# A change to a kernel

A Trainium2 kernel in raw Bass. Each change is traced through the code before it is run; then its result is given, and at the end why.

## The inputs

From the reference program:

~~~python
kernel_name = 'mk_xattn_ffn_d4_seqx_r8_8037a9'
~~~

The reference program's inputs, by name, type and shape:

~~~text
x: float32 [32, 56, 128]
ctx_768: float32 [32, 1500, 96]
mask_BxS2_bf1: bool [32, 1500]
L0_xattn_Wq: float32 [128, 128]
L0_xattn_bq: float32 [128]
L0_xattn_Wkv: float32 [256, 96]
L0_xattn_bkv: float32 [256]
L0_xattn_Wo: float32 [128, 128]
L0_xattn_bo: float32 [128]
L0_ffn_gate_w: float32 [9, 128]
L0_ffn_dyn_gate_w: float32 [8, 64, 128]
L0_ffn_dyn_up_w: float32 [8, 64, 128]
L0_ffn_dyn_down_w: float32 [8, 128, 64]
L0_ffn_sh_gate_w: float32 [1, 256, 128]
L0_ffn_sh_up_w: float32 [1, 256, 128]
L0_ffn_sh_down_w: float32 [1, 128, 256]
L1_xattn_Wq: float32 [128, 1024]
L1_xattn_Wk: float32 [96, 1024]
L1_xattn_Wv: float32 [96, 1024]
L1_xattn_Wo: float32 [1024, 128]
L1_xattn_bo: float32 [128]
L1_ffn_router_w: float32 [4, 128, 4]
L1_ffn_router_b: float32 [4, 4]
L1_ffn_ln_g: float32 [4, 4, 128]
L1_ffn_ln_b: float32 [4, 4, 128]
L1_ffn_w1: float32 [4, 4, 128, 512]
L1_ffn_b1: float32 [4, 4, 512]
L1_ffn_w2: float32 [4, 4, 512, 128]
L1_ffn_b2: float32 [4, 4, 128]
L2_xattn_Wq: float32 [128, 128]
L2_xattn_Wk: float32 [96, 128]
L2_xattn_Wv: float32 [96, 128]
L2_xattn_Wo: float32 [128, 128]
L2_ffn_Wg: float32 [8, 128]
L2_ffn_W1: float32 [8, 256, 128]
L2_ffn_W2: float32 [8, 256, 128]
L2_ffn_W3: float32 [8, 128, 256]
L3_xattn_Wq: float32 [128, 128]
L3_xattn_bq: float32 [128]
L3_xattn_Wk: float32 [96, 128]
L3_xattn_bk: float32 [128]
L3_xattn_Wv: float32 [96, 128]
L3_xattn_bv: float32 [128]
L3_ffn_weight: float32 [128, 128]
L3_ffn_bias: float32 [128]
~~~

## The kernel

This version passes the check below. Parts that the changes do not touch are left out, as marked.

~~~python
from contextlib import ExitStack
import concourse.bass as bass
from concourse import mybir
F32 = mybir.dt.float32
F32R = mybir.dt.float32r
U8 = mybir.dt.uint8
U32 = mybir.dt.uint32
ALU = mybir.AluOpType
ACT = mybir.ActivationFunctionType
AX = mybir.AxisListType
P = 128
D = 128
B, L = 32, 56
S, C = 1500, 96
T = B * L
NT = T // P
KT, NK = 12, 125
BANKS, BK = 3, 500
GT = KT // BANKS
CR = C + 2
CO = C + 1
PAIR = 2 * L
NP = B // 2
TC = 448
NC = T // TC
BIG = 1.5 * 2.0 ** 127
EPS = 1e-5
HEADS = 16
CAP = 280
ONLY = None
ROUND = 12582912.0
class Stage:
    def __init__(self, nc, ctx, name):
        self.nc, self.ctx, self.name, self.sems = nc, ctx, name, []
        ctx.callback(self.release)
    def release(self):
        if self.sems:
            self.nc.clear_and_free_semaphores(self.sems)
            self.nc.all_engine_barrier()
    def sb(self, name, shape, dt=F32):
        return self.ctx.enter_context(self.nc.sbuf_tensor(f"{self.name}_{name}", shape, dt))
    def ps(self, name, shape):
        return self.ctx.enter_context(self.nc.psum_tensor(f"{self.name}_{name}", shape, F32))
    def sem(self, name):
        self.sems.append(self.nc.alloc_semaphore(f"{self.name}_{name}"))
        return self.sems[-1]
def chain(eng, sem):
    count = [0]
    def link(ins):
        count[0] += 1
        ins.then_inc(sem, 1)
        eng.wait_ge(sem, count[0])
    return link
def constants(nc, g):
    with ExitStack() as ctx:
# ... lines 56 to 59 left out
        def _(dve):
            link = chain(dve, dved)
            link(dve.memset(g.ones[:], 1.0))
            link(dve.memset(g.zeros[:], 0.0))
            link(dve.memset(g.xnt[:, T:T + 2 * PAIR], 0.0))
            link(dve.memset(g.half[:], -0.5))
        @block.gpsimd
        def _(pool):
            pool.memset(g.ident[:], 0.0).then_inc(cleared, 1)
            pool.memset(g.tri[:], 1.0).then_inc(cleared, 1)
            pool.memset(g.hm8[:], 1.0).then_inc(cleared, 1)
            pool.memset(g.hm64[:], 1.0).then_inc(cleared, 1)
            picks = ((g.pick_f0, 12, 64), (g.pick_f1, ME, 128), (g.pick_f2, 8, 256))
            for tile, _, _ in picks:
                pool.memset(tile[:], 1.0).then_inc(cleared, 1)
            pool.iota(g.iota8[:], [[1, 8]], base=0, channel_multiplier=0,
                      allow_small_or_imprecise_dtypes=True).then_inc(cleared, 1)
            pool.wait_ge(cleared, 8)
            pool.affine_select(out=g.ident[:], in_=g.ident[:], compare_op=ALU.not_equal, fill=1.0, base=0,
                               pattern=[[-1, P]], channel_multiplier=1).then_inc(cleared, 1)
            pool.affine_select(out=g.tri[:], in_=g.tri[:], compare_op=ALU.is_ge, fill=0.0, base=0,
                               pattern=[[1, P]], channel_multiplier=-1).then_inc(cleared, 1)
            def band(tile, cols, width, n):
                pool.affine_select(out=tile, in_=tile, compare_op=ALU.is_ge, fill=0.0, base=0,
                                   pattern=[[-width, cols]], channel_multiplier=1).then_inc(cleared, 1)
                pool.wait_ge(cleared, n + 1)
                pool.affine_select(out=tile, in_=tile, compare_op=ALU.is_ge, fill=0.0, base=width - 1,
                                   pattern=[[width, cols]], channel_multiplier=-1).then_inc(cleared, 1)
            band(g.hm8[:], 16, 8, 10)
            band(g.hm64[:], 2, 64, 12)
            for tile, cols, width in picks:
                v = tile[:].rearrange("e (c w) -> e c w", w=width)
                pool.affine_select(out=v, in_=v, compare_op=ALU.is_equal, fill=0.0, base=0,
                                   pattern=[[-1, cols], [0, width]], channel_multiplier=1).then_inc(cleared, 1)
            pool.wait_ge(cleared, 17)
            pool.tensor_copy(g.pick_f0[:, 9 * 64:12 * 64].rearrange("e (c w) -> e c w", w=64),
                             g.pick_f0[:, 8 * 64:9 * 64].rearrange("e (c w) -> e c w", c=1).broadcast_to([9, 3, 64])
                             ).then_inc(cleared, 1)
            pool.wait_ge(cleared, 18)
def context_prep(nc, g, ctx_d, mask_d, ctx_t):
    with ExitStack() as ctx:
# ... lines 101 to 127 left out
            def pair(i, first):
                for h in range(2):
                    pe.wait_ge(loaded[h], 16 * (i + 1))
                    for k in range(BANKS):
                        if not first:
                            pe.wait_ge(kept, 6 * i + 3 * h + k - 5)
                        for q in range(GT):
                            m = pe.transpose(ps[3 * h + k][0:C, q * NK:(q + 1) * NK], nat[:, h, k * GT + q, :],
                                             g.ident[0:NK, 0:NK])
                        m.then_inc(turned, 1)
# ... lines 138 to 141 left out
        def _(dve):
            dve.memset(tr[C:C + 1, :, :], 1.0).then_inc(ones, 1)
            dve.wait_ge(mask_in, 16)
            dve.tensor_scalar(maskf[:].rearrange("b (t p) -> b t p", t=KT),
                              mask8[:].rearrange("b (p t) -> b t p", t=KT), -1.0, None, ALU.add
                              ).then_inc(mask_done, 1)
            dve.wait_ge(mask_done, 1)
            dve.tensor_scalar(maskf[:], maskf[:], BIG, None, ALU.mult).then_inc(mask_done, 1)
            def pair(i, first):
                for h in range(2):
                    for k in range(BANKS):
                        dve.wait_ge(turned, 6 * i + 3 * h + k + 1)
                        if not first and k == 0:
                            dve.wait_ge(stored[h], 16 * i)
                        dve.tensor_copy(tr[0:C, h, k * BK:(k + 1) * BK], ps[3 * h + k][0:C, 0:BK]).then_inc(kept, 1)
# ... lines 157 to 160 left out
        def _(act):
            act.wait_ge(ones, 1)
            with act.Fori(0, NP) as i:
                for h in range(2):
                    act.wait_ge(kept, 6 * i + 3 * h + 3)
                    act.dma_start(ctx_t[bass.ds(2 * i + h, 1), 0:CO, :].rearrange("o r s -> (o r) s"), tr[:, h, :]
                                  ).then_inc(stored[h], 16)
            for h in range(2):
                act.wait_ge(stored[h], 16 * NP)
def renorm(nc, g, name, base, addt=None, scale=None, raw_t=None, norm=True):
    with ExitStack() as ctx:
# ... lines 172 to 181 left out
        def bc(x, a, b):
            return x[:, a:b].rearrange("p (t o) -> p t o", o=1).broadcast_to([P, b - a, D])
        @block.tensor
        def _(pe):
# ... lines 186 to 203 left out
        def _(dve):
            link = chain(dve, dved)
            for n, a, b in groups:
# ... lines 207 to 209 left out
                if addt is not None:
                    dve.wait_ge(turned, n + 1)
                    dve.tensor_tensor(v, v, psa[n][:, 0:b - a, :], ALU.add).then_inc(based, 1)
                    dve.wait_ge(based, n + 1)
                if norm:
                    link(dve.tensor_reduce(mu[:, a:b], v, AX.X, ALU.add))
                    link(dve.tensor_scalar(mu[:, a:b], mu[:, a:b], 1.0 / D, None, ALU.mult))
                    link(dve.tensor_tensor(xc[:, a:b, :], v, bc(mu, a, b), ALU.subtract))
                    link(dve.tensor_tensor(sq[:, a:b, :], xc[:, a:b, :], xc[:, a:b, :], ALU.mult))
                    link(dve.tensor_reduce(var[:, a:b], sq[:, a:b, :], AX.X, ALU.add))
                    dve.tensor_scalar(var[:, a:b], var[:, a:b], 1.0 / D, EPS, ALU.mult, ALU.add).then_inc(varred, 1)
            for n, a, b in groups if norm else ():
                dve.wait_ge(powed, n + 1)
                dve.tensor_tensor(g.xn[:, a:b, :], xc[:, a:b, :], bc(rstd, a, b), ALU.mult).then_inc(normed, 1)
        @block.gpsimd
        def _(pool):
            for n, a, b in groups if norm else ():
                pool.wait_ge(varred, n + 1)
                pool.tensor_tensor(rstd[:, a:b], var[:, a:b], g.half[:, a:b], ALU.pow).then_inc(powed, 1)
        @block.scalar
        def _(act):
            for n, a, b in groups if raw_t is not None else ():
                act.wait_ge(raw_turned, n + 1)
                act.activation(raw_t[:, a * P:b * P].rearrange("p (t c) -> p t c", c=P), psb[n][:, 0:b - a, :],
                               ACT.Copy).then_inc(raw_kept, 1)
            for n, a, b in groups if norm else ():
                act.wait_ge(back, n + 1)
                act.activation(g.xnt[:, a * P:b * P].rearrange("p (t c) -> p t c", c=P), psb[n][:, 0:b - a, :],
                               ACT.Copy).then_inc(kept, 1)
def attention(nc, g, name, ctx_d, ctx_t, heads, kc, scale, loads, turns, masked, q_bias, o_bias, mask_row, vo_direct):
    hc = heads // kc
    with ExitStack() as outer:
        so = Stage(nc, outer, name)
        a_w = so.sb("a", [P, heads, CR])
        vo = so.sb("vo", [CO, heads, D])
        cb = so.sb("cb", [CR, heads])
        ob = so.sb("ob", [P, 1])
        with ExitStack() as ctx:
            st = Stage(nc, ctx, name + "w")
            buf = {n: st.sb(n, shape) for n, shape, _ in loads}
            wkm, wvm = st.sb("wkm", [P, heads, CR]), st.sb("wvm", [P, heads, CO])
            ps = [st.ps(f"ps{n}", [P, 512]) for n in range(8)]
            cleared, loaded, made, kept, mixed = (st.sem(x) for x in ("cleared", "loaded", "made", "kept", "masked"))
            tile = dict(buf, wkm=wkm, wvm=wvm, a=a_w, vo=vo, cb=cb, ob=ob)
            clears = [(tile[n][:], v) for n, v in masked["clear"]]
            if mask_row:
                clears += [(cb[C:CR, :], 1.0), (cb[C:CO, :], 0.0)]
            moves = [(tile[n], f, src) for n, _, ls in loads for f, src in ls]
            moves += [(tile[n], f, src) for n, f, src in masked["direct"]]
# ... lines 259 to 261 left out
            for k in range(kc):
                for h0 in range(0, hc, hg):
                    a, b = k * hc + h0, k * hc + h0 + hg
                    jobs.append((lambda k=k: tile["wq"][:, k, :], lambda a=a, b=b: wkm[:, a:b, :], D, hg * CR,
                                 lambda a=a, b=b: a_w[:, a:b, :], scale))
            if q_bias:
                for h in range(heads):
                    jobs.append((lambda h=h: wkm[:, h, :], lambda: tile["bq"][:, 0:1], CR, 1,
                                 lambda h=h: cb[:, h:h + 1], scale))
            if not vo_direct:
# ... lines 272 to 276 left out
            def _(sp):
                sp.wait_ge(cleared, len(clears))
                for t, f, src in moves:
                    with nc.allow_non_contiguous_dma(reason="biases as columns"):
                        sp.dma_start(f(t), src).then_inc(loaded, 16)
                sp.wait_ge(loaded, 16 * len(moves))
# ... lines 283 to 298 left out
            def _(dve):
# ... lines 300 to 304 left out
                for n, (_, _, rows, cols, dst, sc) in enumerate(jobs):
                    if n == nturn:
                        dve.wait_ge(kept, nturn) if nturn else None
                        dve.wait_ge(loaded, 16 * len(moves))
                        for q, (dst_w, src_w, w) in enumerate(((wkm, "wkT", CR), (wvm, "wvT", CO))):
                            if q == 1 and vo_direct:
                                continue
# ... lines 312 to 315 left out
                            else:
                                m4 = hm[:, 0:hc].rearrange("p (k h c) -> p k h c", k=1, c=1)
                                ins = dve.tensor_tensor(d4, s4.broadcast_to([P, kc, hc, w]),
                                                        m4.broadcast_to([P, kc, hc, w]), ALU.mult)
                            ins.then_inc(mixed, 1)
                    dve.wait_ge(made, n + 1)
# ... lines 322 to 335 left out
        with ExitStack() as ctx:
            st = Stage(nc, ctx, name + "m")
            raw = st.sb("raw", [CR, slots, S])
            cxt = st.sb("cxt", [CR, slots, 2, S], F32R)
            cn = st.sb("cn", [NK, slots, KT, CO])
            q32 = st.sb("q32", [CR, TC])
            qhi, qlo = (st.sb(n, [CR, slots, width if full else P], F32R) for n in ("qhi", "qlo"))
            prob = st.sb("prob", [P, 2, S])
            prob_t = st.sb("prob_t", [NK, 2, KT, P])
# ... lines 345 to 351 left out
            ctxt_in = [st.sem(f"ctxt_in{h}") for h in range(slots)]
            high_made = [st.sem(f"high_made{h}") for h in range(slots)]
            low_made = [st.sem(f"low_made{h}") for h in range(slots)]
            (ones_set, scored, bank_maxed, maxed, exped, turned, kept_dve, kept_act, summed, denned, normed,
# ... lines 356 to 360 left out
            def sequences(u):
                u %= nu
                return [u * slots // nu] if full else [2 * u, 2 * u + 1]
            def first_of(u):
                return not full or u % nu % (nu // 2) == 0
            def used(h):
                return (h + 1) * nu // 2 if full else h // 2 + 1
            peel = -(-4 // nu)
            behind = 1 + 3 // nu
            def steps(eng, step):
                for i in range(peel):
                    for u in range(nu):
                        step(i, u)
                with eng.Fori(peel, ng if full else ng - 1) as i:
                    for u in range(nu):
                        step(i, u)
                if not full:
                    for u in range(nu):
                        step(ng - 1, u)
                for u in range(4):
                    step(ng, u)
            def live(i, u, lag):
                return not isinstance(i, int) or 0 <= nu * i + u - lag < total
            def later(i, u, lag):
                return not isinstance(i, int) or nu * i + u - lag > 0
            def low_part(eng, i, h):
                eng.wait_ge(high_made[h], i + 1)
                eng.tensor_tensor(cxt[:, h, 1, :], raw[:, h, :], cxt[:, h, 0, :].bitcast(F32), ALU.subtract
                                  ).then_inc(low_made[h], 1)
            @block.sync
            def _(sp):
                sp.wait_ge(ones_set, 3)
                def load_turned(i, first):
                    for h in range(slots):
                        if not first:
                            sp.wait_ge(low_made[h], i)
                        sp.dma_start(raw[:, h, :], ctx_t[bass.ds(slots * i + h, 1), :, :].rearrange("o r s -> (o r) s")
                                     ).then_inc(ctxt_in[h], 16)
                def load(i, first):
                    for h in range(slots):
                        if not first:
                            sp.wait_ge(summed, nu * i - nu + used(h))
                        sp.dma_start(cn[:, h, :, 0:C],
                                     ctx_v[:, bass.ds(slots * i + h, 1), :, :].rearrange("p o t c -> p (o t) c")
                                     ).then_inc(ctx_in[h], 16)
                load_turned(0, True)
                load_turned(1, False)
                load(0, True)
                with sp.Fori(1, ng - 1) as i:
                    load_turned(i + 1, False)
                    load(i, False)
                load(ng - 1, False)
                for h in range(slots):
                    sp.wait_ge(ctx_in[h], 16 * ng)
                    sp.wait_ge(ctxt_in[h], 16 * ng)
            @block.gpsimd
            def _(pool):
                def split(i, first):
                    for h in range(slots):
                        if full:
                            pool.wait_ge(ctxt_in[h], 16 * (i + 1))
                            if not first:
                                pool.wait_ge(scored, BANKS * (nu * i - nu + used(h)))
                            pool.tensor_copy(cxt[:, h, 0, :], raw[:, h, :]).then_inc(high_made[h], 1)
                        if full or h % 2:
                            low_part(pool, i, h)
                split(0, True)
                with pool.Fori(1, ng) as i:
                    split(i, False)
            @block.tensor
            def _(pe):
                def queries(i, q):
                    n = nq * i + q
                    if not isinstance(n, int) or n > 0:
                        pe.wait_ge(q_kept, n)
                    if q == 0 and (not isinstance(i, int) or i > behind):
                        pe.wait_ge(out_kept, i - behind)
                    for h in range(hq):
                        m = pe.matmul(ps_q[0:CR, h * tg:(h + 1) * tg], a_w[:, q * hq + h, :],
                                      g.xnt[:, bass.ds(i * tg, tg)], start=True, stop=True)
                    m.then_inc(q_made, 1)
                def scores(i, u):
                    v = nu * i + u
                    for h in sequences(u) if first_of(u) else ():
                        pe.wait_ge(low_made[h], i + 1)
                    if u == 0:
                        pe.wait_ge(q_kept, nq * (i + 1))
                    for k in range(BANKS):
                        if later(i, u, 0):
                            pe.wait_ge(exped, BANKS * (v - 1) + k + 1)
                        keys = slice(k * BK, (k + 1) * BK)
                        for h in sequences(u):
                            at = (slice(u * P - h * width, (u + 1) * P - h * width)) if full else slice(0, P)
                            for part, w in ((qhi, 0), (qhi, 1), (qlo, 0)):
                                m = pe.matmul(ps_s[:, k, 0:BK], part[:, h, at], cxt[:, h, w, keys],
                                              start=(part is qhi and w == 0 and h == sequences(u)[0]),
                                              stop=(part is qlo and h == sequences(u)[-1]))
                        m.then_inc(scored, 1)
                def turn(i, u, k):
                    v = nu * i + u
                    pe.wait_ge(exped, BANKS * v + k + 1)
                    if k < 2:
                        if later(i, u, 0):
                            pe.wait_ge(*((kept_dve, 2 * v) if k == 0 else (kept_act, v)))
                    else:
                        pe.wait_ge(kept_dve, 2 * v + 1)
                    for q in range(GT):
                        t = k * GT + q
                        m = pe.transpose(ps_t[(BANKS * u + k) % 2][0:NK, q * P:(q + 1) * P],
                                         prob[:, u % 2, t * NK:(t + 1) * NK], g.ident[:])
                    m.then_inc(turned, 1)
                def sums(i, u):
                    v = nu * i + u
                    pe.wait_ge(kept_dve, 2 * v + 2)
                    pe.wait_ge(kept_act, v + 1)
                    for h in sequences(u) if first_of(u) else ():
                        pe.wait_ge(ctx_in[h], 16 * (i + 1 + (u // nu)))
                    if later(i, u, 0):
                        pe.wait_ge(normed, v)
# ... lines 480 to 487 left out
                def o_turn(i, u):
                    v = nu * i + u
                    pe.wait_ge(normed, v + 1)
                    if later(i, u, 0):
                        pe.wait_ge(o_kept, v)
                    pe.transpose(ps_r[0:CO, 0:P], on[:, u % 2, :], g.ident[:]).then_inc(o_turned, 1)
                def project(i):
                    pe.wait_ge(o_kept, nu * (i + 1))
                    n = nq * (i + behind + 1)
                    pe.wait_ge(q_kept, min(n, nq * (ng + 1)) if isinstance(i, int) else n)
                    for h in range(heads):
                        m = pe.matmul(ps_q[:, 0:tg], vo[:, h, :], on_t[:, :, h * L:(h + 1) * L],
                                      start=(h == 0), stop=(h == heads - 1))
                    m.then_inc(projected, 1)
# ... lines 502 to 522 left out
            def _(dve):
                def queries(i):
                    for q in range(nq):
                        n = nq * i + q
                        src = ps_q[0:CR, 0:hq * tg].rearrange("p (h b l) -> p b h l", h=hq, b=slots)
                        mid = q32[:, 0:hq * tg].rearrange("p (b h l) -> p b h l", b=slots, h=hq)
                        bias = cb[:, q * hq:(q + 1) * hq].rearrange("p (b h l) -> p b h l", b=1, l=1)
                        dve.wait_ge(q_made, n + 1)
                        dve.tensor_tensor(mid, src, bias.broadcast_to([CR, slots, hq, L]), ALU.add
                                          ).then_inc(q_added, 1)
                        if full:
# ... lines 534 to 547 left out
                def maxima(i, u):
                    s = u % 2
                    v = nu * i + u
                    for k in range(BANKS):
                        dve.wait_ge(scored, BANKS * v + k + 1)
                        dve.tensor_reduce(bank_max[:, s, k:k + 1], ps_s[:, k, 0:BK], AX.X, ALU.max
                                          ).then_inc(bank_maxed, 1)
                    dve.wait_ge(bank_maxed, BANKS * (v + 1))
                    dve.tensor_reduce(neg_max[:, s:s + 1], bank_max[:, s, :], AX.X, ALU.max, negate=True
                                      ).then_inc(maxed, 1)
                def keep(i, u, k):
                    v = nu * i + u
                    dve.wait_ge(turned, BANKS * v + k + 1)
                    if later(i, u, 1):
                        dve.wait_ge(summed, v - 1)
                    dve.tensor_copy(prob_t[:, u % 2, k * GT:(k + 1) * GT, :],
                                    ps_t[(BANKS * u + k) % 2][0:NK, :].rearrange("p (t r) -> p t r", t=GT)
                                    ).then_inc(kept_dve, 1)
                def normalise(i, u):
                    s = u % 2
                    v = nu * i + u
                    dve.wait_ge(summed, v + 1)
                    dve.reciprocal(den[:, s:s + 1], ps_o[:, C:CO]).then_inc(denned, 1)
                    dve.wait_ge(denned, v + 1)
                    if later(i, u, 1):
                        dve.wait_ge(o_turned, v - 1)
                    dve.tensor_scalar(on[:, s, :], ps_o[:, 0:CO], den[:, s:s + 1], None, ALU.mult
                                      ).then_inc(normed, 1)
                def step(i, u):
                    if live(i, u, 0):
                        maxima(i, u)
                    if live(i, u, 1):
                        keep(i, u - 1, 0)
                        keep(i, u - 1, 1)
                    if live(i, u, 0) and u == nu - 1:
                        queries(i + 1)
                    if not full and live(i, u, -nu):
                        low_part(dve, i + 1, 2 * u)
                    if live(i, u, 2):
                        normalise(i, u - 2)
# ... lines 588 to 597 left out
            def _(act):
                def high_part(i, u):
                    for h in sequences(u):
                        act.wait_ge(ctxt_in[h], 16 * (i + 1))
                        act.activation(cxt[:, h, 0, :], raw[:, h, :], ACT.Copy).then_inc(high_made[h], 1)
                def exps(i, u):
                    s = u % 2
                    v = nu * i + u
                    act.wait_ge(maxed, v + 1)
                    if later(i, u, 1):
                        act.wait_ge(turned, BANKS * (v - 1))
                    for k in range(BANKS):
                        act.activation(prob[:, s, k * BK:(k + 1) * BK], ps_s[:, k, 0:BK], ACT.Exp,
                                       bias=neg_max[:, s:s + 1]).then_inc(exped, 1)
                def keep(i, u):
                    v = nu * i + u
                    act.wait_ge(turned, BANKS * (v + 1))
                    if later(i, u, 1):
                        act.wait_ge(summed, v - 1)
                    act.activation(prob_t[:, u % 2, 2 * GT:KT, :],
                                   ps_t[(BANKS * u + 2) % 2][0:NK, :].rearrange("p (t r) -> p t r", t=GT),
                                   ACT.Copy).then_inc(kept_act, 1)
                def o_keep(i, u):
                    v = nu * i + u
                    act.wait_ge(o_turned, v + 1)
                    if u % nu == 0 and (not isinstance(i, int) or v > 0):
                        act.wait_ge(projected, i + u // nu)
                    flat = on_t[:].rearrange("p b c -> p (b c)")
                    act.activation(flat[:, u % nu * P:(u % nu + 1) * P], ps_r[0:CO, 0:P], ACT.Copy
                                   ).then_inc(o_kept, 1)
                def out(i):
                    act.wait_ge(projected, i + 1)
                    act.activation(g.addt[:, bass.ds(i * tg, tg)], ps_q[:, 0:tg], ACT.Identity,
                                   bias=ob[:, 0:1]).then_inc(out_kept, 1)
                def step(i, u):
                    if live(i, u, 0):
                        exps(i, u)
                    if (u - 4) % nu == nu - 1 and live(i, u, 4):
                        out(i + (u - 4) // nu)
                    if live(i, u, 3):
                        o_keep(i, u - 3)
                    if live(i, u, 1):
                        keep(i, u - 1)
                    if not full and live(i, u, -nu):
                        high_part(i + 1, u)
# ... lines 643 to 646 left out
def head_rows(x, part):
    if len(x.shape) == 2:
        return x.rearrange("(h k d) c -> k h d c", h=HEADS, k=2)[part]
    return x.rearrange("(h k d) -> k h d", h=HEADS, k=2)[part]
def col(x):
    return x.rearrange("(p o) -> p o", o=1)
def spread(x, n):
    return x.rearrange("p (t o) -> p t o", o=1).broadcast_to([P, NT, n])
def logits(nc, g, name, xt, experts, w_dram, b_dram, w_turned, out):
    with ExitStack() as ctx:
        st = Stage(nc, ctx, name)
        raw, w, bias = st.sb("raw", [16, D]), st.sb("w", [D, experts]), st.sb("bias", [1, experts])
        psw, psl = st.ps("psw", [P, 512]), st.ps("psl", [P, NT, experts])
        loaded, turned, kept, made, done = (st.sem(x) for x in ("loaded", "turned", "kept", "made", "done"))
# ... lines 661 to 663 left out
        def _(sp):
            if b_dram is not None:
                sp.dma_start(bias[:], b_dram.rearrange("(o e) -> o e", o=1)).then_inc(loaded, 16)
            sp.dma_start(w[:] if w_turned else raw[0:experts, :], w_dram).then_inc(loaded, 16)
            sp.wait_ge(loaded, 16 * n_in)
        @block.tensor
        def _(pe):
            pe.wait_ge(loaded, 16 * n_in)
            if not w_turned:
                pe.transpose(psw[:, 0:experts], raw[0:experts, :], g.ident[0:experts, 0:experts]).then_inc(turned, 1)
                pe.wait_ge(kept, 1)
            for t in range(NT):
                if b_dram is not None:
                    pe.matmul(psl[:, t, :], g.ones[0:1, :], bias[:], start=True, stop=False)
                m = pe.matmul(psl[:, t, :], xt[:, t * P:(t + 1) * P], w[:], start=b_dram is None, stop=True)
            m.then_inc(made, 1)
        @block.vector
        def _(dve):
            if not w_turned:
                dve.wait_ge(turned, 1)
                dve.tensor_copy(w[:], psw[:, 0:experts]).then_inc(kept, 1)
            dve.wait_ge(made, 1)
            dve.tensor_copy(out, psl[:, :, :]).then_inc(done, 1)
# ... lines 687 to 693 left out
        def _(pe):
            for n in range(4):
                for t in range(4 * n, min(4 * n + 4, NT)):
                    m = pe.transpose(ps[n][0:experts, (t % 4) * P:(t % 4 + 1) * P], src[:, t, :], g.ident[:])
                m.then_inc(made, 1)
        @block.vector
        def _(dve):
            for n in range(4):
                a, b = 512 * n, min(512 * n + 512, T)
                dve.wait_ge(made, n + 1)
                dve.tensor_copy(dst[0:experts, a:b], ps[n][0:experts, 0:b - a]).then_inc(kept, 1)
def route_mixer(nc, g, full, gw):
    with ExitStack() as ctx:
# ... lines 707 to 720 left out
        def _(dve):
            link = chain(dve, dved)
            def exp(tile):
                exps.append(tile)
                dve.wait_ge(exped, len(exps))
            def tt(out, a, b, op):
                link(dve.tensor_tensor(out, a, b, op))
            def ask(ins):
                ins.then_inc(asked, 1)
            link(dve.tensor_copy(dyn[:], full[:, :, 0:8]))
            for t in range(NT):
                dve.max(top[:, t, :], dyn[:, t, :]).then_inc(dved, 1)
            dve.wait_ge(dved, 1 + NT)
            for t in range(NT):
# ... lines 735 to 737 left out
            def link(ins):
                done[0] += 1
                ins.then_inc(dved, 1)
                dve.wait_ge(dved, done[0])
            link(dve.tensor_copy(idxf[:], idx[:]))
            link(dve.scalar_tensor_tensor(mag[:], dyn[:], -1.0, dyn[:], ALU.mult, ALU.max))
            ask(dve.tensor_tensor(ptop[:], top[:], top[:, :, 0:1].broadcast_to([P, NT, 8]), ALU.subtract))
            exp(ptop[:])
            link(dve.tensor_reduce(s1[:], ptop[:], AX.X, ALU.add))
            link(dve.reciprocal(s1[:], s1[:]))
            link(dve.tensor_tensor(ptop[:], ptop[:], spread(s1[:], 8), ALU.mult))
# ... lines 749 to 751 left out
            for k in range(4):
                thr = top[:, :, k:k + 1].broadcast_to([P, NT, 8])
                link(dve.tensor_scalar(valid[:], csum[:], 0.75, None, ALU.is_lt))
                link(dve.tensor_tensor(csum[:], csum[:], ptop[:, :, k], ALU.add))
                link(dve.tensor_tensor(hot[:], idxf[:, :, k:k + 1].broadcast_to([P, NT, 8]),
                                       g.iota8[:].rearrange("p (o e) -> p o e", o=1).broadcast_to([P, NT, 8]),
                                       ALU.is_equal))
                link(dve.tensor_tensor(e1[:], thr, dyn[:], ALU.subtract))
                link(dve.tensor_scalar(s2[:], top[:, :, k], -1.0, None, ALU.mult))
                link(dve.tensor_tensor(s2[:], s2[:], top[:, :, k], ALU.max))
                link(dve.tensor_tensor(e2[:], mag[:], spread(s2[:], 8), ALU.max))
                link(dve.tensor_scalar(e2[:], e2[:], 1e-37, None, ALU.max))
                link(dve.reciprocal(e2[:], e2[:]))
                link(dve.tensor_tensor(e2[:], e1[:], e2[:], ALU.mult))
                link(dve.tensor_scalar(e2[:], e2[:], 0.2, None, ALU.is_le))
                link(dve.tensor_tensor(e2[:], e2[:], alive[:], ALU.mult))
                ask(dve.tensor_scalar(e3[:], e1[:], 0.0, -1.0, ALU.max, ALU.mult))
                exp(e3[:])
                link(dve.tensor_tensor(e3[:], e3[:], e2[:], ALU.mult))
                link(dve.tensor_reduce(s1[:], e3[:], AX.X, ALU.add))
                link(dve.reciprocal(s1[:], s1[:]))
                link(dve.tensor_tensor(s1[:], s1[:], valid[:], ALU.mult))
                link(dve.tensor_tensor(e1[:], hot[:], spread(s1[:], 8), ALU.mult))
                link(dve.tensor_tensor(rw[:], rw[:], e1[:], ALU.add))
                link(dve.tensor_tensor(alive[:], alive[:], hot[:], ALU.subtract))
            link(dve.tensor_reduce(s1[:], rw[:], AX.X, ALU.add))
            link(dve.reciprocal(s1[:], s1[:]))
            link(dve.tensor_tensor(rw[:], rw[:], spread(s1[:], 8), ALU.mult))
# ... lines 780 to 782 left out
            for t in range(1, NT):
                link(dve.tensor_tensor(carry[:, t, :], carry[:, t - 1, :], pst[:, (t - 1) * 8:t * 8], ALU.add))
            link(dve.tensor_tensor(carry[:], carry[:], ps[:, 0:NT * 8].rearrange("p (t e) -> p t e", e=8), ALU.add))
            link(dve.tensor_scalar(carry[:], carry[:], float(CAP), None, ALU.is_le))
            dve.wait_ge(masked, 1)
            link(dve.tensor_tensor(mask[:], mask[:], carry[:], ALU.mult))
            link(dve.tensor_scalar(e1[:], mask[:], -1.0, BIG, ALU.add, ALU.mult))
            link(dve.tensor_tensor(w9[:, :, 0:8], dyn[:], e1[:], ALU.add))
            link(dve.tensor_copy(w9[:, :, 8:9], full[:, :, 8:9]))
            link(dve.tensor_reduce(s1[:], w9[:], AX.X, ALU.max))
            ask(dve.tensor_tensor(w9[:], w9[:], spread(s1[:], 9), ALU.subtract))
            exp(w9[:])
            link(dve.tensor_reduce(s1[:], w9[:], AX.X, ALU.add))
            link(dve.reciprocal(s1[:], s1[:]))
            link(dve.tensor_tensor(w9[:], w9[:], spread(s1[:], 9), ALU.mult))
            link(dve.tensor_reduce(s1[:], w9[:, :, 0:8], AX.X, ALU.add))
            link(dve.tensor_tensor(rw[:], rw[:], spread(s1[:], 8), ALU.mult))
            link(dve.tensor_tensor(gw[:, :, 0:8], rw[:], mask[:], ALU.mult))
            link(dve.tensor_copy(gw[:, :, 8:9], w9[:, :, 8:9]))
        @block.scalar
        def _(act):
            for n, tile in enumerate(exps):
                act.wait_ge(asked, n + 1)
                act.activation(tile, tile, ACT.Exp).then_inc(exped, 1)
        @block.tensor
        def _(pe):
            pe.wait_ge(masked, 1)
            m = mask[:].rearrange("p t e -> p (t e)")
            pe.matmul(ps[:, 0:NT * 8], g.tri[:], m, start=True, stop=True)
            pe.matmul(pst[:, 0:NT * 8], g.ones[:], m, start=True, stop=True).then_inc(counted, 1)
def route_top2(nc, g, name, lg, experts, of_probs, w, wsum):
    with ExitStack() as ctx:
# ... lines 815 to 822 left out
        def _(dve):
            link = chain(dve, dved)
            if of_probs:
                link(dve.memset(v[:], -1.0))
                link(dve.tensor_reduce(s1[:], lg, AX.X, ALU.max))
                dve.tensor_tensor(v[:, :, 0:experts], lg, spread(s1[:], experts), ALU.subtract).then_inc(asked, 1)
                dve.wait_ge(exped, 1)
                link(dve.tensor_reduce(s1[:], v[:, :, 0:experts], AX.X, ALU.add))
                link(dve.reciprocal(s1[:], s1[:]))
                link(dve.tensor_tensor(v[:, :, 0:experts], v[:, :, 0:experts], spread(s1[:], experts), ALU.mult))
            else:
                link(dve.tensor_copy(v[:], lg))
            for t in range(NT):
                link(dve.max(top[:, t, :], v[:, t, :]))
            for t in range(NT):
                link(dve.max_index(idx[:, t, :], top[:, t, :], v[:, t, :]))
            link(dve.tensor_copy(idxf[:], idx[:]))
            iota = g.iota8[:].rearrange("p (o e) -> p o e", o=1).broadcast_to([P, NT, 8])
            link(dve.tensor_tensor(h0[:], idxf[:, :, 0:1].broadcast_to([P, NT, 8]), iota, ALU.is_equal))
            link(dve.tensor_tensor(h1[:], idxf[:, :, 1:2].broadcast_to([P, NT, 8]), iota, ALU.is_equal))
            if not of_probs:
                dve.tensor_tensor(v[:, :, 0:2], top[:, :, 0:2], top[:, :, 0:1].broadcast_to([P, NT, 2]),
                                  ALU.subtract).then_inc(asked, 1)
                dve.wait_ge(exped, 1)
                link(dve.tensor_copy(top[:, :, 0:2], v[:, :, 0:2]))
            link(dve.tensor_tensor(s1[:], top[:, :, 0], top[:, :, 1], ALU.add))
            link(dve.reciprocal(s1[:], s1[:]))
            link(dve.tensor_tensor(s2[:], top[:, :, 1], s1[:], ALU.mult))
            link(dve.tensor_tensor(s1[:], top[:, :, 0], s1[:], ALU.mult))
            link(dve.tensor_tensor(h0[:], h0[:], spread(s1[:], 8), ALU.mult))
            link(dve.tensor_tensor(h1[:], h1[:], spread(s2[:], 8), ALU.mult))
            link(dve.tensor_tensor(w, h0[:, :, 0:experts], h1[:, :, 0:experts], ALU.add))
            if wsum is not None:
                link(dve.tensor_reduce(wsum, w, AX.X, ALU.add))
        @block.scalar
        def _(act):
            act.wait_ge(asked, 1)
            t = v[:, :, 0:experts if of_probs else 2]
            act.activation(t, t, ACT.Exp).then_inc(exped, 1)
def gated_mlp(nc, g, name, packs, up_srcs, down_srcs, pick, experts, gwt):
    with ExitStack() as outer:
        so = Stage(nc, outer, name)
        wg, wu, wd = (so.sb(n, [P, packs, D]) for n in ("wg", "wu", "wd"))
        with ExitStack() as ctx:
            st = Stage(nc, ctx, name + "w")
            raw = [st.sb(f"raw{n}", [P, packs, D]) for n in range(2)] + [st.sb("raw2", [P, packs * P])]
            ps = [st.ps(f"ps{n}", [P, 512]) for n in range(8)]
            loaded, made, kept = st.sem("loaded"), st.sem("made"), st.sem("kept")
            jobs = [(raw[w][:, k, :], (wg, wu)[w][:, k, :]) for w in range(2) for k in range(packs)]
            jobs += [(raw[2][:, k * P:(k + 1) * P], wd[:, k, :]) for k in range(packs)]
            n_in = len(up_srcs) + len(down_srcs)
            block = ctx.enter_context(nc.Block())
            @block.sync
            def _(sp):
                for w, k, n, src in up_srcs:
                    sp.dma_start(raw[w][:, k:k + n, :], src.rearrange("(k p) d -> p k d", p=P)).then_inc(loaded, 16)
                for k, n, src in down_srcs:
                    sp.dma_start(raw[2][:, k * P:(k + n) * P].rearrange("d (e i) -> d e i", e=src.shape[0]),
                                 src.rearrange("e d i -> d e i")).then_inc(loaded, 16)
                sp.wait_ge(loaded, 16 * n_in)
            @block.tensor
            def _(pe):
                pe.wait_ge(loaded, 16 * n_in)
                for n, (src, _) in enumerate(jobs):
                    if n >= 8:
                        pe.wait_ge(kept, n - 7)
                    pe.transpose(ps[n % 8][:, 0:P], src, g.ident[:]).then_inc(made, 1)
            @block.vector
            def _(dve):
                for n, (_, dst) in enumerate(jobs):
                    dve.wait_ge(made, n + 1)
                    dve.tensor_copy(dst, ps[n % 8][:, 0:P]).then_inc(kept, 1)
# ... lines 895 to 904 left out
                def down(c, k):
                    n = packs * c + k
                    pe.wait_ge(weighted, n + 1)
                    pe.matmul(ps_y[:, 0:TC], wd[:, k, :], hid[:, k % 2, :], start=(k == 0), stop=(k == packs - 1)
                              ).then_inc(added, 1)
# ... lines 910 to 931 left out
                def chunk(c, first):
                    for k in range(packs):
                        n = packs * c + k
                        act.wait_ge(gated, n + 1)
                        if not first or k >= 2:
                            act.wait_ge(upped, n - 1)
                        act.activation(sg[:, k % 2, :], ps_g[k % 2][:, 0:TC], ACT.Silu).then_inc(silued, 1)
                    act.wait_ge(added, packs * (c + 1))
                    act.activation(g.addt[:, bass.ds(c * TC, TC)], ps_y[:, 0:TC], ACT.Copy).then_inc(kept, 1)
# ... lines 941 to 945 left out
                def chunk(c, first):
                    for k in range(packs):
                        n = packs * c + k
                        dve.wait_ge(silued, n + 1)
                        dve.wait_ge(made, n + 1)
                        dve.tensor_tensor(up[:, k % 2, :], sg[:, k % 2, :], ps_u[k % 2][:, 0:TC], ALU.mult
                                          ).then_inc(upped, 1)
                        dve.wait_ge(upped, n + 1)
                        if not first or k >= 2:
                            dve.wait_ge(added, n - 1)
                        dve.tensor_tensor(hid[:, k % 2, :], up[:, k % 2, :], ps_w[k % 2][:, 0:TC], ALU.mult
                                          ).then_inc(weighted, 1)
# ... lines 958 to 960 left out
ME, MF = 4, 4
def moe_layer(nc, g, name, w1_d, w2_d, b1_d, b2_d, lg_d, lb_d, gwt):
    with ExitStack() as ctx:
# ... lines 964 to 973 left out
        def _(sp):
            sp.dma_start(w1[:].rearrange("h e k f -> h e (k f)"), w1_d.rearrange("e h f -> h e f")).then_inc(loaded, 16)
            with nc.allow_non_contiguous_dma(reason="vectors as columns"):
                sp.dma_start(b1[:], b1_d.rearrange("e (k p) -> p e k", p=P)).then_inc(loaded, 16)
                for t, src in ((b2, b2_d), (lng, lg_d), (lnb, lb_d)):
                    sp.dma_start(t[:], src.rearrange("e h -> h e")).then_inc(loaded, 16)
            sp.dma_start(w2[:].rearrange("p e k h -> p (e k) h"), w2_d.rearrange("e (k p) h -> p (e k) h", p=P)
                         ).then_inc(loaded, 16)
            sp.wait_ge(loaded, 96)
# ... lines 983 to 986 left out
                def down(e, k):
                    n = 16 * c + 4 * e + k
                    pe.wait_ge(gelued, n + 1)
                    if k == 0 and not (first and e < 2):
                        pe.wait_ge(yed, 4 * c + e - 1)
                    pe.matmul(ps_y[e % 2][:, 0:TC], w2[:, e, k, :], hid[:, k % 2, :], start=(k == 0), stop=(k == MF - 1)
                              ).then_inc(summed, 1)
# ... lines 994 to 1016 left out
            def chunk(c, first):
                for e in range(ME):
                    for k in range(MF):
                        n = 16 * c + 4 * e + k
                        act.wait_ge(upped, n + 1)
                        if not (first and e == 0 and k < 2):
                            act.wait_ge(summed, n - 1)
                        act.activation(hid[:, k % 2, :], ps_h[k % 2][:, 0:TC], ACT.Gelu, bias=b1[:, e, k:k + 1]
                                       ).then_inc(gelued, 1)
# ... lines 1026 to 1029 left out
        def _(dve):
            dve.wait_ge(loaded, 96)
            def scale(c, e, first):
                m = 4 * c + e
                if not (first and e < 2):
                    dve.wait_ge(upped, 4 * (m - 1))
                dve.tensor_scalar(xe[:, e % 2, :], g.xnt[:, bass.ds(c * TC, TC)], lng[:, e:e + 1], lnb[:, e:e + 1],
                                  ALU.mult, ALU.add).then_inc(scaled, 1)
            def chunk(c, first):
                scale(c, 0, first)
                for e in range(ME):
# ... lines 1041 to 1048 left out
                    if e == 0:
                        dve.scalar_tensor_tensor(out, ps_y[0][:, 0:TC], b2[:, 0:1], wb[:, 0, :], ALU.add, ALU.mult
                                                 ).then_inc(yed, 1)
                    else:
                        dve.scalar_tensor_tensor(y[:], ps_y[e % 2][:, 0:TC], b2[:, e:e + 1], wb[:, e % 2, :],
                                                 ALU.add, ALU.mult).then_inc(yed, 1)
                        dve.wait_ge(yed, m + 1)
                        dve.tensor_tensor(out, out, y[:], ALU.add).then_inc(added, 1)
            chunk(0, True)
            with dve.Fori(1, NC) as c:
                chunk(c, False)
def mx_linear(nc, g, w_d, b_d):
    with ExitStack() as ctx:
# ... lines 1062 to 1071 left out
        def _(sp):
            sp.dma_start(w[:, 0, :], w_d).then_inc(loaded, 16)
            with nc.allow_non_contiguous_dma(reason="bias as a column"):
                sp.dma_start(b[:], col(b_d)).then_inc(loaded, 16)
            sp.wait_ge(loaded, 32)
        @block.vector
        def _(dve):
            link = chain(dve, dved)
            def quantise(x, n):
                v = x.rearrange("p t (k c) -> p (t k) c", c=32)
                y, a, r, s = (i[:, 0:n, :].rearrange("p t (k c) -> p (t k) c", c=32) for i in t)
                m = 4 * n
                bc = lambda q: q[:, 0:m].rearrange("p (k o) -> p k o", o=1).broadcast_to([P, m, 32])
                link(dve.tensor_reduce(sc[:, 0:m], v, AX.X, ALU.max, apply_absolute_value=True))
                link(dve.tensor_scalar(sc[:, 0:m], sc[:, 0:m], 1.0 / 7.5, 1e-30, ALU.mult, ALU.max))
                link(dve.reciprocal(rs[:, 0:m], sc[:, 0:m]))
                link(dve.tensor_tensor(y, v, bc(rs), ALU.mult))
                link(dve.scalar_tensor_tensor(a, y, -1.0, y, ALU.mult, ALU.max))
                link(dve.tensor_scalar(r, a, 2.0, -4.0, ALU.is_ge, ALU.mult))
                link(dve.tensor_scalar(a, a, 4.0, -2.0, ALU.is_ge, ALU.mult))
                link(dve.scalar_tensor_tensor(r, r, 8.0, a, ALU.add, ALU.add))
                link(dve.reciprocal(a, r))
                link(dve.tensor_tensor(y, y, r, ALU.mult))
                link(dve.tensor_scalar(s, y, ROUND, None, ALU.add))
                link(dve.tensor_scalar(s, s, -ROUND, None, ALU.add))
                link(dve.tensor_tensor(r, s, y, ALU.subtract))
                link(dve.tensor_scalar(r, r, 0.5, None, ALU.is_ge))
# ... lines 1099 to 1114 left out
        def _(pe):
            pe.wait_ge(quantised, 1)
            for n in range(4):
                for q in range(4 * n, min(4 * n + 4, NT)):
                    m = pe.transpose(ps[n][:, (q % 4) * P:(q % 4 + 1) * P], g.xn[:, q, :], g.ident[:])
                m.then_inc(turned, 1)
            pe.wait_ge(quantised, 2)
            pe.transpose(ps[4][:, 0:P], w[:, 0, :], g.ident[:]).then_inc(turned, 1)
            pe.wait_ge(kept, 5)
            for c in range(NC):
                pe.matmul(ps[c][:, 0:TC], wt[:], xt[:, c * TC:(c + 1) * TC], start=True, stop=True).then_inc(made, 1)
        @block.scalar
        def _(act):
            act.wait_ge(loaded, 32)
            for c in range(NC):
                act.wait_ge(made, c + 1)
                act.activation(g.addt[:, c * TC:(c + 1) * TC], ps[c][:, 0:TC], ACT.Identity, bias=b[:, 0:1]
                               ).then_inc(done, 1)
class Globals:
    pass
def build(nc, a, out):
    with ExitStack() as ctx:
# ... lines 1137 to 1143 left out
        g.half = st.sb("half", [P, NT])
        g.zeros = st.sb("zeros", [P, 16])
        ctx_t = nc.dram_tensor("ctx_t", [B, CR, S], F32, kind="Internal").ap()
        constants(nc, g)
# ... lines 1148 to 1152 left out
                def _(sp):
                    sp.dma_start(g.x[:], a["x"].rearrange("b l d -> (b l) d").rearrange("(t p) d -> p t d", p=P)
                                 ).then_inc(loaded, 16)
                    sp.wait_ge(loaded, 16)
# ... lines 1157 to 1159 left out
        def attend(name, **kw):
            attention(nc, g, name, ctx_d, ctx_t, **kw)
        def sub0():
# ... lines 1163 to 1169 left out
            attend("a0", heads=HEADS, kc=1, scale=8.0 ** -0.5,
                   loads=[("wkT", [P, 1, CR], moves_k), ("wvT", [P, 1, CO], moves_v),
                          ("wq", [P, 1, D], [(lambda t: t[:, 0, :], w["Wq"])]),
                          ("wo_raw", [D, P], [(lambda t: t[:], w["Wo"])]), ("wo", [P, 1, D], []),
# ... lines 1174 to 1193 left out
        def sub2():
# ... lines 1195 to 1201 left out
            attend("a1", heads=HEADS, kc=8, scale=64.0 ** -0.5,
                   loads=[("wkT", [P, 8, CR], []), ("wvT", [P, 8, CO], []), ("wq", [P, 8, D], []),
                          ("wk_raw", [C, 1024], [(lambda t: t[:], w["Wk"])]),
                          ("wv_raw", [C, 1024], [(lambda t: t[:], w["Wv"])]),
# ... lines 1206 to 1220 left out
                    def _(dve):
                        dve.tensor_copy(hid[:], g.xn[:]).then_inc(copied, 1)
# ... lines 1223 to 1235 left out
        def sub4():
            w = {k: a["L2_xattn_" + k] for k in ("Wq", "Wk", "Wv", "Wo")}
            attend("a2", heads=HEADS, kc=1, scale=8.0 ** -0.5,
                   loads=[("wkT", [P, 1, CR], []), ("wvT", [P, 1, CO], []), ("wq", [P, 1, D], []),
                          ("wk_raw", [C, P], [(lambda t: t[:], w["Wk"])]),
                          ("wv_raw", [C, P], [(lambda t: t[:], w["Wv"])]),
# ... lines 1242 to 1249 left out
        def sub5():
            with ExitStack() as c2:
                s2 = Stage(nc, c2, "f2")
                lg, gw, gwt = s2.sb("lg", [P, NT, 8]), s2.sb("gw", [P, NT, 8]), s2.sb("gwt", [8, T])
                f = {k: a["L2_ffn_" + k] for k in ("Wg", "W1", "W2", "W3")}
                logits(nc, g, "f2l", g.xnt, 8, f["Wg"], None, False, lg[:])
                route_top2(nc, g, "f2r", lg[:], 8, False, gw[:], None)
                turn_weights(nc, g, "f2t", 8, gw, gwt)
                fl = lambda x: x.rearrange("e i d -> (e i) d")
                gated_mlp(nc, g, "f2m", 16, [(0, 0, 16, fl(f["W1"])), (1, 0, 16, fl(f["W2"]))], [(0, 16, f["W3"])],
                          g.pick_f2, 8, gwt)
            renorm(nc, g, "n6", g.x, g.addt)
        def sub6():
            w = {k: a["L3_xattn_" + k] for k in ("Wq", "bq", "Wk", "bk", "Wv", "bv")}
            attend("a3", heads=1, kc=1, scale=1.0,
                   loads=[("wkT", [P, 1, CR], [(lambda t: t[:, 0, C:C + 1], col(w["bk"]))]), ("wq", [P, 1, D], []),
                          ("wk_raw", [C, P], [(lambda t: t[:], w["Wk"])]),
                          ("wq_raw", [D, P], [(lambda t: t[:], w["Wq"])]),
# ... lines 1268 to 1275 left out
        def sub7():
            mx_linear(nc, g, a["L3_ffn_weight"], a["L3_ffn_bias"])
            renorm(nc, g, "n8", g.x, g.addt, norm=False)
# ... lines 1279 to 1286 left out
                def _(sp):
                    sp.dma_start(out.rearrange("b l d -> (b l) d").rearrange("(t p) d -> p t d", p=P), g.x[:]
                                 ).then_inc(stored, 16)
                    sp.wait_ge(stored, 16)
_INS = ["x", "ctx_768", "mask_BxS2_bf1", "L0_xattn_Wq", "L0_xattn_bq", "L0_xattn_Wkv", "L0_xattn_bkv", "L0_xattn_Wo",
# ... lines 1292 to 1297 left out
def kernel(**inputs):
# ... lines 1299 to 1304 left out
    for name in _INS:
# ... lines 1306 to 1309 left out
        args[name] = nc.dram_tensor(f"in_{name}", a.shape, _mybir.dt.from_np(a.dtype), kind="ExternalInput").ap()
    out = nc.dram_tensor("out_0", (B, L, D), F32, kind="ExternalOutput").ap()
# ... lines 1312 to 1315 left out
~~~

## The check

Each version is built for the chip and then run in the instruction-level simulator with its race detector on. The run must end, and the outputs must be finite and agree with the reference within bounds. A version can fail by a data race, a semaphore race, a deadlock, NaN or inf, wrong values, a read of memory that it has not written, or a refusal by the build. The simulator fills memory that was never written with NaN and refuses most reads of bytes that still belong to an earlier tile.

## Change 1, to the kernel above

~~~diff
--- before.py
+++ after.py
@@ -421,7 +421,7 @@
                             pool.wait_ge(ctxt_in[h], 16 * (i + 1))
                             if not first:
                                 pool.wait_ge(scored, BANKS * (nu * i - nu + used(h)))
-                            pool.tensor_copy(cxt[:, h, 0, :], raw[:, h, :]).then_inc(high_made[h], 1)
+                            pool.tensor_tensor(cxt[:, h, 0, :], raw[:, h, :], raw[:, h, :], ALU.max).then_inc(high_made[h], 1)
                         if full or h % 2:
                             low_part(pool, i, h)
                 split(0, True)
~~~

### Trace

1. The diff has one hunk, in `split` on the Pool queue of `attention`. `pool.tensor_copy(cxt[:, h, 0, :], raw[:, h, :])` becomes `pool.tensor_tensor(cxt[:, h, 0, :], raw[:, h, :], raw[:, h, :], ALU.max)`. It touches `raw` (F32, [CR, slots, S]), `cxt` plane 0 (F32R, [CR, slots, 2, S]) and `high_made[h]`. The increment is still 1, and the waits around it are unchanged.

2. Shapes. CR = 98 and S = 1500. Output and both inputs are each [98, 1500], with dim 0 as partitions and a contiguous last dim. Both inputs are the same view, so they start on partition 0, as the output does. No step leaves a row, and no allocation changes.

3. Is the instruction legal on this engine? All operands are in SBUF (`st.sb`), so the Trainium skill's GPSIMD rule against PSUM is not met. Two-input elementwise work on this engine is described there as slower (about 2.6 cycles per element), not illegal. The dtype combination is already exercised by Pool two lines below: `low_part(pool, i, h)` issues `tensor_tensor` with output `cxt[:, h, 1, :]` in F32R and an F32 `raw` input. Only the operator differs: `ALU.max` in place of `ALU.subtract`. The skill does not give a list of operators per engine; max is named in its engine-selection table as an elementwise op that GPSIMD can do more slowly.

4. Value. max(a, a) is a for every finite a. Rows 0 to 95 hold context, row 96 holds ones and row 97 holds the mask. The mask row is 0 or (0 - 1) * BIG = -1.5 * 2^127, about -2.55e38, which is finite in fp32. Max adds nothing to it, so no overflow appears. A zero's sign could matter only to a product with zero, which changes no score.

5. Does the high part still get rounded to F32R? The rounding of the copy came from the output dtype of `cxt`, and that dtype is the same here. If the rounding were different, `low_part` computes `raw - cxt[:, h, 0, :].bitcast(F32)` from what was actually stored. The pair high plus low therefore still follows `raw`, with the residue itself stored as F32R by a `tensor_tensor`. The split corrects itself against the stored high part.

6. Who writes `raw` before the read? `load_turned` sends `ctx_t` row block slots*i + h and adds 16 to `ctxt_in[h]`. Pool waits `ctxt_in[h] >= 16 * (i + 1)`: 16 at i = 0, 32 at i = 1, 16 * ng on the last trip. The load of i + 1 into the same `raw` waits `low_made[h] >= i + 1`, so at i = 0 the next load waits for 1. At most one load per `ctxt_in[h]` is in flight, hence the full count means landed data. The second read of `raw` lies in the same instruction, under the same wait.

7. Overwrite of `cxt` plane 0. On later trips Pool waits `scored >= BANKS * (nu * i - nu + used(h))`, so the matmuls that read slot h in trip i - 1 are done. At i = 1, h = 0 with two slots that is 3 * (nu / 2). The new instruction sits behind that wait exactly as the old one did.

8. Is the next Pool instruction ordered behind the slower one? The skill warns that consecutive Pool instructions are no barrier between cores. `low_part` starts with `eng.wait_ge(high_made[h], i + 1)`, and the new instruction increments `high_made[h]` on completion, once per trip: 1, 2, up to ng. The read of plane 0 is closed by that wait. `low_made[h]` is raised only afterwards, and PE waits on it before `scores`.

9. The longer Pool time and the shared SBUF port pair with VectorE: can they deadlock? The port lock is held per instruction, and the loser waits until it ends. No semaphore count depends on duration, so this costs time only.

10. The definitions of `full`, `slots`, `nu` and `width` are in lines left out. If `full` is false, the changed line is not issued in that stage and `high_part` on ScalarE does the work. Both cases leave the counts alone.

11. Weighing: no fault was found. The riskiest new access is the second read of `raw[:, h, :]`, closed by `pool.wait_ge(ctxt_in[h], 16 * (i + 1))` on one side and by `sp.wait_ge(low_made[h], i)` on the other. A small doubt remains over the build's acceptance of max on this engine with an F32R output. The forecast is a pass, with a slower split.

Verdict before the run: it passes the check (chance of passing: 95 in 100).

### Result

The version was refused by the build.

~~~text
AssertionError: tensor_tensor on nc.gpsimd: max with in0 dt.float32, in1 dt.float32 and out dt.float32r has no Pool-engine datapath: with a floating-point out the Pool engine runs only pow, or add, subtract and mult on floating-point inputs (neuron-cc: NCC_IBIR766 "the Pool engine only supports pow/add/subtract/mult for float TensorTensor", or NCC_IXCG966 / NCC_IXCG083 when in0 is a 32- or 64-bit integer); use nc.vector.tensor_tensor
  line 1161, in attend: attention(nc, g, name, ctx_d, ctx_t, **kw)
  line 416, in attention: @block.gpsimd
  line 427, in _: split(0, True)
  line 424, in split: pool.tensor_tensor(cxt[:, h, 0, :], raw[:, h, :], raw[:, h, :], ALU.max).then_inc(high_made[h], 1)
~~~

## Trying a fix

The message refuses `max` on `nc.gpsimd` with float32 inputs and a float32r output: with a floating-point output Pool runs only pow, or add, subtract and mult on floating-point inputs. Its line 424 is the changed instruction in `split`, reached while the kernel is built. Step 3 took the `ALU.subtract` in `low_part` as evidence for the dtypes, but it does not cover the operator; step 11 only doubted it. A repair that keeps a two-input `tensor_tensor` on Pool needs a listed operator that returns `raw` unchanged. `mult` by 1.0 does so, with a column of `g.ones`, which the constants stage fills. Moving the instruction to VectorE, as the message offers, would put it on another queue and its waits with it. The other printed Pool `tensor_tensor` calls use `subtract` and `pow`.

~~~diff
--- before.py
+++ after.py
@@ -422,5 +422,6 @@
                             if not first:
                                 pool.wait_ge(scored, BANKS * (nu * i - nu + used(h)))
-                            pool.tensor_tensor(cxt[:, h, 0, :], raw[:, h, :], raw[:, h, :], ALU.max).then_inc(high_made[h], 1)
+                            pool.tensor_tensor(cxt[:, h, 0, :], raw[:, h, :], g.ones[0:CR, 0:1].broadcast_to([CR, S]),
+                                               ALU.mult).then_inc(high_made[h], 1)
                         if full or h % 2:
                             low_part(pool, i, h)
~~~

The operator `mult` is on the message's list, and the F32R output already occurs in `low_part`. Multiplying by 1.0 keeps every finite value, the mask row included, and all counts and waits stay. The new input, `g.ones`, is read at partitions 0 to 97, is used as a matrix of 128 rows elsewhere, and no printed line rewrites it after the constants stage. The remaining risk is the build's view of the zero-step broadcast, which looks small. Chance of passing: 92 in 100.

The patched version passed the check.

The run confirms that the build accepts `ALU.mult` on Pool with an F32R output and the broadcast column of `g.ones`, with values within bounds; it was not run on a chip. The patch cures the fault for the check and adds no order. It keeps a two-input `tensor_tensor` on Pool, giving up `ALU.max` and the second read of `raw`. The forecast's "matrix of 128 rows" rests on left-out declarations.

## Why change 1 failed

The deciding rule is the one that the build's message states: which operators Pool can run in a `tensor_tensor` with a floating-point output. It is checked while the kernel is built, here under `split(0, True)`, before any wait or value can matter. The original `tensor_copy` was not a `tensor_tensor`, so the rule did not apply to it.

The Trainium skill's GPSIMD engine-selection table recommends VectorE for elementwise add/mul/max and puts GPSIMD in its column of engines not to use. Read as support for float max on Pool, it disagrees with the message.

On a chip. The build refuses this version, so no program exists and nothing reaches a chip.

The trace in hindsight. Step 3 went wrong. It noted that "Only the operator differs: `ALU.max` in place of `ALU.subtract`" and then took the operator as legal. It leaned on a table row that recommends VectorE for add/mul/max, and a recommendation of another engine is no evidence that Pool can run float max.

The printed code gave a warning. Pool's floating `tensor_tensor` calls there use only `ALU.subtract` (in `low_part`) and `ALU.pow` (in `renorm`). Each `ALU.max` in a printed `tensor_tensor` of the kernel before the change stands on the Vector engine, as in `route_mixer`. That pattern proves no rule, but it leaves `ALU.max` on Pool without support.

Step 11 put the remaining doubt on "max on this engine with an F32R output". That was the right place, but the doubt was given almost no weight. The rule covers any floating-point output, so F32R is not the special cause, and the patched version passes with it. Steps 4 to 8, on values and waits, never come into play in the refused version.

To carry over. When a change puts a `tensor_tensor` with a floating-point output on the Pool engine or alters its operator, check the operator itself: pow, or add, subtract and mult on floating-point inputs. A neighbouring call with the same dtypes and another operator does not settle it.
